# A change to a kernel

A Trainium2 kernel in raw Bass. Each change is traced through the code before it is run; then its result is given, and at the end why.

## The inputs

From the reference program:

~~~python
kernel_name = 'mk_adaln_d2_jaxref_r8_0219d5'
~~~

The reference program's inputs, by name, type and shape:

~~~text
L0_attn_x: float32 [8, 512, 128]
L0_attn_norm1_g: float32 [128]
L0_attn_norm1_b: float32 [128]
L0_attn_qkv_w: float32 [384, 128]
L0_attn_proj_w: float32 [128, 128]
L0_attn_proj_b: float32 [128]
L0_attn_norm2_g: float32 [128]
L0_attn_norm2_b: float32 [128]
L0_attn_fc1_w: float32 [512, 128]
L0_attn_fc1_b: float32 [512]
L0_attn_fc2_w: float32 [128, 512]
L0_attn_fc2_b: float32 [128]
L0_ffn_Wg: float32 [8, 128, 512]
L0_ffn_Wu: float32 [8, 128, 512]
L0_ffn_Wd: float32 [8, 512, 128]
L0_c: float32 [8, 128]
L0_wmod: float32 [128, 768]
L1_attn_Wqkv: float32 [128, 384]
L1_attn_Wout: float32 [128, 128]
L1_attn_head_scales: float32 [8]
L1_attn_head_dirs: float32 [8, 3]
L1_ffn_Wq: float32 [16, 64, 128]
L1_ffn_Wk: float32 [16, 64, 128]
L1_ffn_Wv: float32 [8, 64, 128]
L1_ffn_Ws: float32 [16, 8, 128]
L1_ffn_Wd: float32 [16, 8, 128]
L1_ffn_Wo: float32 [8, 128, 64]
L1_c: float32 [8, 128]
L1_wmod: float32 [128, 768]
~~~

## The kernel

This version passes the check below. Parts that the changes do not touch are left out, as marked.

~~~python
from contextlib import ExitStack
import concourse.bass as bass
from concourse import mybir
F32 = mybir.dt.float32
BF16 = mybir.dt.bfloat16
ALU = mybir.AluOpType
ACT = mybir.ActivationFunctionType
X_AXIS = mybir.AxisListType.X
P = 128
NB = 8
T = 512
NT = T // P
H0, D0 = 16, 8
NJ = 4
NE = 8
H1, D1 = 8, 16
HS, DS = 16, 64
NP = HS // 2
VW = DS + 1
# ... lines 20 to 28 stand in the diff
SA0, CA0, GA0, SB0, CB0, GB0, SA1, CA1, GA1, SB1, CB1, GB1 = range(12)
LNS = 6
# ... lines 31 to 38 stand in the diff
        def sb(name, shape, dt=F32):
            return ctx.enter_context(nc.sbuf_tensor(name, shape, dt))
        def sem(name, per=0):
            s = ctx.enter_context(nc.semaphore(name))
            PER[name] = per
            return s, per
        ident = sb("ident", [P, P])
        ident_bf = sb("ident_bf", [P, P], BF16)
        causal_bf = sb("causal_bf", [P, P], BF16)
        block8 = sb("block8", [P, P])
        head_of8 = sb("head_of8", [P, H0])
        head_of16 = sb("head_of16", [P, H1])
        ones_row = sb("ones_row", [1, P])
        first_wins = sb("first_wins", [P, NE])
# ... lines 53 to 56 left out
        fc2T = sb("fc2T", [P, NJ, P])
        proj_b_row = sb("proj_b_row", [1, NT, P])
        cols = sb("cols", [P, 9])
        Wg = sb("Wg", [P, NE, T])
        Wu = sb("Wu", [P, NE, T])
        Wd = sb("Wd", [P, NE, NJ, P])
        W1 = sb("W1", [P, 3 * P])
        Wout = sb("Wout", [P, P])
        WqT = sb("WqT", [P, HS * DS])
        WkT = sb("WkT", [P, HS * DS])
        WvT = sb("WvT", [P, NE * DS])
        gatesT = sb("gatesT", [P, 2 * P])
        WoT = sb("WoT", [P, NJ, P])
        mod = sb("mod", [P, NB, 12])
# ... lines 71 to 76 stand in the diff
        nrm = nrm_o1[:, 0:NT * P].rearrange("p (i c) -> p i c", i=NT)
        o1 = nrm_o1[:, :].rearrange("p (i h d) -> p i h d", i=NT, h=H1)
        stats = sb("stats", [P, NT, 6])
        mv = sb("mv", [P, NT, 2])
        pause = sb("pause", [P, 1])
        vareps = sb("vareps", [P, NT])
        rstd = sb("rstd", [P, NT])
        modA = sb("modA", [P, 12])
        modB = sb("modB", [P, 12])
        arena = sb("arena", [P, 6144])
        def part(at, shape):
# ... lines 88 to 91 left out
            v = arena[:, at:at + n]
# ... lines 93 to 111 left out
        hid = part(3584, [NJ, T])
# ... lines 113 to 128 left out
        hdB = sb("hdB", [P, T])
        gate = part(0, [2, NT, HS, NE])
        eq = part(1024, [2 * NT * HS, NE])
        cand = part(2048, [2 * NT * HS, NE])
        oh1 = part(3072, [2 * NT * HS, NE])
        oh2 = part(4096, [2 * NT * HS, NE])
# ... lines 135 to 138 left out
        mixv = sb("mixv", [P, NT, HS, NE])
        masko = sb("masko", [P, NT, HS, NE])
        maskB = sb("maskB", [P, NT, HS, NE])
        pv = sb("pv", [P, 2, NE * DS])
        prod = sb("prod", [P, 2, HS * NE * DS // NQ])
        vals = sb("vals", [P, NT, HS, VW])
        qsT = sb("qsT", [P, 2, NP, P])
        ksT = sb("ksT", [P, NP, T])
        nmax = sb("nmax", [P, 2])
        pr = sb("pr", [P, 2, T])
        prT = sb("prT", [P, 2, T])
        oa = sb("oa", [P, 2, HS, VW])
        rden = sb("rden", [P, 2, HS])
        coef = sb("coef", [P, 2, HS, NE])
        ym = sb("ym", [P, NE * DS])
        ymT = sb("ymT", [P, NJ, P])
        resg = sb("resg", [P, P])
        xout = sb("xout", [P, NT, P])
        bank = [ctx.enter_context(nc.psum_tensor(f"bank{i}", [P, T], F32)) for i in range(8)]
        F0, F1, F2, F3, S0, S1, TB, OB = bank
        def tiles(t):
            return t[:, :].rearrange("p (i c) -> p i c", i=NT)
        def wait(eng, s, b, k):
            number, offset = b
            k += offset * s[1]
            if not (isinstance(number, int) and number * s[1] + k == 0):
                eng.wait_ge(s[0], number * s[1] + k)
        small_in = sem("small_in")
        raw_in = sem("raw_in")
# ... lines 168 to 204 left out
        fc1_ps = sem("fc1_ps", NJ)
        hid_r = sem("hid_r", NJ)
# ... lines 207 to 212 left out
        gu_g = sem("gu_g", NE * NJ)
        gu_u = sem("gu_u", NE * NJ)
        silu_r = sem("silu_r", NE * NJ)
        act_r = sem("act_r", NE * NJ)
        down_ps = sem("down_ps", NE * NJ)
# ... lines 218 to 235 left out
        attT1_r = sem("attT1_r", 1)
        WoutG_r = sem("WoutG_r", 1)
        out1_ps = sem("out1_ps", 1)
        x5_r = sem("x5_r", 1)
        gate_ps = sem("gate_ps", 2)
        gate_r = sem("gate_r", 2)
        topk_v = sem("topk_v", 9)
        topk_g = sem("topk_g", 2)
        sig_e = sem("sig_e", 1)
        sig_v = sem("sig_v", 2)
        mix_g = sem("mix_g", 3)
# ... lines 247 to 261 stand in the diff
        maskB_r = sem("maskB_r", 1)
        xcopy_r = sem("xcopy_r", 1)
        o_ps = sem("o_ps", NT * NG)
# ... lines 265 to 274 stand in the diff
        stored = sem("stored", 16)
        block = ctx.enter_context(nc.Block())
        raw_qkv = part(0, [3, P])
        raw_proj = part(384, [P])
        raw_fc1 = part(512, [4, P])
        raw_fc2 = part(1024, [4, P])
        raw_wq = part(1536, [8, P])
        raw_wk = part(2560, [8, P])
        raw_wv = part(3584, [4, P])
        raw_wo = part(4096, [4, P])
        raw_gates = xin[:, 0:2, :]
        wmod = [ksT[:, 0:2, :].rearrange("p a c -> p (a c)")[:, 0:768],
                ksT[:, 2:4, :].rearrange("p a c -> p (a c)")[:, 0:768]]
        crow = [ksT[0:NB, 4, 0:P], ksT[0:NB, 5, 0:P]]
        cexp = [ksT[0:NB, 4, P:2 * P], ksT[0:NB, 5, P:2 * P]]
        crec = [ksT[0:NB, 4, 2 * P:3 * P], ksT[0:NB, 5, 2 * P:3 * P]]
        csil = [ksT[0:NB, 4, 3 * P:4 * P], ksT[0:NB, 5, 3 * P:4 * P]]
        cT = [ksT[:, 6, 0:NB], ksT[:, 6, NB:2 * NB]]
        col_rows = ksT[0:9, 6, P:2 * P]
        dirs = ksT[0:1, 7, 0:P]
        sdirs = ksT[0:1, 7, P:2 * P]
        scales = ksT[0:1, 7, 2 * P:2 * P + H1]
# ... lines 297 to 305 left out
        turns = ([(raw_qkv[:, i, :], qkvT[:, i * P:(i + 1) * P]) for i in range(3)]
# ... lines 307 to 309 left out
                 + [(raw_wq[:, i, :], WqT[:, i * P:(i + 1) * P]) for i in range(8)]
                 + [(raw_wk[:, i, :], WkT[:, i * P:(i + 1) * P]) for i in range(8)]
                 + [(raw_wv[:, i, :], WvT[:, i * P:(i + 1) * P]) for i in range(4)]
                 + [(raw_wo[:, i, :], WoT[:, i, :]) for i in range(4)]
# ... lines 314 to 316 left out
        def schedule(stages, work):
            for main, beside in work:
                total = sum(MARKS[name] for name, _ in main)
                marks = [(name, b, m) for name, b in beside for m in range(1, MARKS[name] + 1)]
# ... lines 321 to 326 left out
                for name, b in main:
                    gen = [stages[name](b), 0] if name in stages else None
                    for m in range(1, MARKS[name] + 1):
# ... lines 330 to 341 left out
        def program(eng, stages):
            def of(names, b, offset=0):
                return [(name, (b, offset)) for name in names]
            schedule(stages, [(of(FRONT_A, 0), []), (of(("experts",), 0), []),
                              (of(FRONT_B, 0) + of(FRONT_A, 1), [])])
            second = eng.alloc_register("second")
            with eng.Fori(1, NB - 1) as b:
                schedule(stages, [(of(("experts",), b), of(("values",), b, -1))])
                eng.reg_mov(second, b)
                c = eng.snap(second, min_val=1, max_val=NB - 2)
                schedule(stages, [(of(("heads",), c, -1), of(FRONT_B, c) + of(FRONT_A, c, 1))])
            last = NB - 1
# ... lines 354 to 359 stand in the diff
                             (3, a["L0_attn_norm2_b"]), (8, a["L0_attn_fc2_b"])):
                sp.dma_start(col_rows[row:row + 1, :], src.rearrange("(o p) -> o p", o=1)).then_inc(small_in[0], 16)
            sp.dma_start(col_rows[4:8, :], a["L0_attn_fc1_b"].rearrange("(j p) -> j p", p=P)).then_inc(small_in[0], 16)
            for i in range(NT):
                sp.dma_start(proj_b_row[:, i, :], a["L0_attn_proj_b"].rearrange("(o p) -> o p", o=1)).then_inc(small_in[0], 16)
            sp.dma_start(crow[0], a["L0_c"]).then_inc(small_in[0], 16)
            sp.dma_start(crow[1], a["L1_c"]).then_inc(small_in[0], 16)
            sp.dma_start(scales, a["L1_attn_head_scales"].rearrange("(o h) -> o h", o=1)).then_inc(small_in[0], 16)
            sp.wait_ge(const_g[0], 3)
            sp.dma_start(dirs.rearrange("o (h d) -> o h d", h=H1)[:, :, 0:3],
                         a["L1_attn_head_dirs"].rearrange("(o h) d -> o h d", o=1)).then_inc(small_in[0], 16)
# ... lines 371 to 390 left out
            def load(b):
                wait(sp, x3_r, b, 0)
                sp.dma_start(xin[:, :, :], a["L0_attn_x"][bass.ds(b[0] + b[1], 1), :, :].rearrange("o (i p) c -> p (o i) c", p=P)).then_inc(x_in[0], 16)
                sp.dma_start(rows0[:, :, :].rearrange("p m c -> p (m c)"), row_table[bass.ds(b[0] + b[1], 1), 0:3 * P].to_broadcast([P, 3 * P])).then_inc(x_in[0], 16)
                wait(sp, WoutG_r, b, 0)
                sp.dma_start(rows1a[:, :], row_table[bass.ds(b[0] + b[1], 1), 3 * P:4 * P].to_broadcast([P, P])).then_inc(rows1a_in[0], 16)
                yield 1
            def values(b):
                wait(sp, xout_r, b, 0)
                sp.dma_start(rows1b[:, :], row_table[bass.ds(b[0] + b[1], 1), 4 * P:5 * P].to_broadcast([P, P])).then_inc(rows1b_in[0], 16)
                yield MARKS["values"]
            def heads(b):
                yield MARKS["heads"] - 1
                wait(sp, xout_r, b, NT)
                sp.dma_start(out[bass.ds(b[0] + b[1], 1), :, :].rearrange("o (i p) c -> p (o i) c", p=P), xout[:, :, :]).then_inc(stored[0], 16)
                yield MARKS["heads"]
            program(sp, {"load": load, "values": values, "heads": heads})
            sp.wait_ge(stored[0], 16 * NB)
        @block.gpsimd
        def _(g):
# ... lines 411 to 420 left out
            g.memset(vals[:, :, :, DS:DS + 1], 1.0)
            for e in range(NE):
                g.memset(first_wins[:, e:e + 1], float(NE - e))
            g.memset(nmax[:, :], 0.0).then_inc(const_g[0], 3)
# ... lines 425 to 446 left out
            def attn0(b):
# ... lines 448 to 453 left out
                g.tensor_tensor(x2g, x2[:, :, :], rows0[:, 2:3, :].to_broadcast([P, NT, P]), ALU.mult).then_inc(x2g_r[0], 1)
# ... lines 455 to 461 left out
            def attn1(b):
# ... lines 463 to 466 left out
                g.tensor_tensor(WoutG[:, :], Wout[:, :], rows1a[:, :], ALU.mult).then_inc(WoutG_r[0], 1)
                yield A1 + N1 + 4
                rstd_of(b, 5)
                yield MARKS["attn1"]
            def gates(b):
                yield 1
                for r in range(2):
                    wait(g, topk_v, b, 2 + 5 * r)
                    g.tensor_tensor(cand, eq, first_wins[:, :].unsqueeze(1).to_broadcast([P, 2 * NT * HS, NE]), ALU.mult).then_inc(topk_g[0], 1)
# ... lines 476 to 478 left out
                half = NT * HS
                o1h = oh1[:, 0:half, :]
                o2h = oh2[:, 0:half, :]
                mixf = mixv[:, :, :, :].rearrange("p i h e -> p (i h) e")
                w1 = cand[:, 0:half, :]
                w2 = cand[:, half:2 * half, :]
                g.tensor_tensor(w1, o1h, sig[:, 0, :].unsqueeze(2).to_broadcast([P, half, NE]), ALU.mult).then_inc(mix_g[0], 1)
                g.tensor_tensor(w2, o2h, sig[:, 1, :].unsqueeze(2).to_broadcast([P, half, NE]), ALU.mult).then_inc(mix_g[0], 1)
                wait(g, mix_g, b, 2)
                g.tensor_tensor(mixf, w1, w2, ALU.add).then_inc(mix_g[0], 1)
                yield 5
            def values(b):
# ... lines 491 to 523 stand in the diff
            def transposes(dst, src, src_tiles=NT):
                for i in range(src_tiles):
                    last = pe.transpose(dst[:, i * P:(i + 1) * P], src(i), ident[:, :])
                return last
            pe.wait_ge(const_g[0], 12)
            pe.wait_ge(raw_in[0], 16 * 12)
            for n in range((NTURN + 3) // 4):
                part = turns[4 * n:4 * n + 4]
                if n >= 2:
                    pe.wait_ge(setup_v[0], n - 1)
                for i, (src, _) in enumerate(part):
# ... lines 535 to 557 left out
            def attn0(b):
# ... lines 559 to 563 left out
                for k, f in enumerate((F2, F3)):
# ... lines 565 to 576 left out
                for k, f in enumerate((F2, F3)):
# ... lines 578 to 594 left out
                for j in range(NJ + 1):
                    if j < NJ:
# ... lines 597 to 599 left out
                    if j >= 1:
                        wait(pe, hid_r, b, j)
                        last = pe.matmul(F1[:, :], fc2T[:, j - 1, :], hid[:, j - 1, :], start=(j == 1), stop=(j == NJ))
                    if j < NJ:
# ... lines 604 to 614 left out
            def experts(b):
                hbT = h1T
                n_all = NE * NJ
                wait(pe, ln_evac, b, 3)
                wait(pe, x3_r, b, 1)
                for n in range(n_all + 1):
                    if n < n_all:
                        e, j = n // NJ, n % NJ
# ... lines 623 to 628 left out
                    if n >= 1:
                        e, j = (n - 1) // NJ, (n - 1) % NJ
# ... lines 631 to 635 left out
                yield MARKS["experts"]
            def attn1(b):
# ... lines 638 to 689 left out
                yield A1 + N1 + 7
                ln_turn(b, 5, F1)
                yield MARKS["attn1"]
            def gates(b):
                wait(pe, ln_evac, b, 5)
                wait(pe, x5_r, b, 1)
                for k, f in enumerate((F0, F2)):
                    for i in range(2):
                        t = 2 * k + i
                        last = pe.matmul(f[:, i * 256:(i + 1) * 256], hdT[:, t * P:(t + 1) * P], gatesT[:, :], start=True, stop=True)
# ... lines 700 to 706 stand in the diff
                            pe.matmul((S0, S1)[i][:, :], hdT[:, i * P:(i + 1) * P], WvT[:, :], start=True, stop=True).then_inc(pv_ps[0], 1)
                    if n % NQ == 0 and n // NQ in (1, 2):
                        i = n // NQ + 1
                        wait(pe, pv_r, b, i - 1)
                        pe.matmul((S0, S1)[i % 2][:, :], hdT[:, i * P:(i + 1) * P], WvT[:, :], start=True, stop=True).then_inc(pv_ps[0], 1)
                    if n % 4 == 2:
                        p = n // 4
                        if p == 0:
                            wait(pe, hdB_r, b, 1)
                            wait(pe, resg_r, b, 0)
                            wait(pe, oa_r, b, 0)
                        if p >= 2:
                            wait(pe, ks_r, b, p - 1)
                        pe.matmul((TB, OB)[p % 2][:, :], WkT[:, p * P:(p + 1) * P], hdB[:, :], start=True, stop=True).then_inc(k_ps[0], 1)
                    yield n + 1
# ... lines 722 to 769 stand in the diff
                        for j in range(NT):
# ... lines 771 to 780 stand in the diff
        def _(s):
            s.wait_ge(small_in[0], 16 * 16)
            for l in range(2):
                s.activation(cexp[l], crow[l], ACT.Exp, scale=-1.0).then_inc(const_v[0], 1)
            s.wait_ge(setup_done[0], 1)
            def ln_out(b, n, dst, src, scale, bias):
                wait(s, ln_T, b, n)
                s.activation(dst, src, ACT.Identity, scale=scale, bias=bias).then_inc(ln_evac[0], 1)
            def attn0(b):
                yield 3
# ... lines 791 to 793 left out
                s.activation(qexp, qmin, ACT.Exp).then_inc(eexp_r[0], 1)
                for k in range(2):
                    wait(s, emin_r, b, 2 + k)
                    s.activation(kexp[:, 2 * k:2 * k + 2, :], kmin[:, 2 * k:2 * k + 2, :], ACT.Exp).then_inc(eexp_r[0], 1)
                    s.activation(v0[:, 2 * k:2 * k + 2, 0:P], (F2, F3)[k][:, :].rearrange("p (i c) -> p i c", i=2)[:, :, P:2 * P], ACT.Copy).then_inc(v0_r[0], 1)
                yield 11
                wait(s, att0_T, b, 1)
                s.activation(attT[:, :], F1[:, :], ACT.Copy).then_inc(attT0_r[0], 1)
# ... lines 802 to 804 left out
                for j in range(NJ):
                    wait(s, fc1_ps, b, j + 1)
                    s.activation(hid[:, j, :], (F2, F3)[j % 2][:, :], ACT.Gelu, bias=cols[:, 4 + j:5 + j]).then_inc(hid_r[0], 1)
# ... lines 808 to 814 left out
            def experts(b):
                for n in range(NE * NJ):
# ... lines 817 to 821 left out
                yield MARKS["experts"]
            def attn1(b):
# ... lines 824 to 827 left out
                s.activation(q1T[:, :], F0[:, :], ACT.Copy).then_inc(q1_r[0], 1)
                wait(s, qkv1_ps, b, 3)
                s.activation(v1[:, :, :, 0:D1], F3[:, :].rearrange("p (i h d) -> p i h d", i=NT, h=H1), ACT.Copy).then_inc(v1_r[0], 1)
                wait(s, k1_r, b, 1)
                for h in range(H1):
                    s.activation(k1z[:, h, :], k1T, ACT.Copy, scale=head_of16[:, h:h + 1]).then_inc(k1z_r[0], 1)
                    yield 4 if h < 4 else A1
                for n in range(N1 + 1):
                    if n < N1:
# ... lines 837 to 840 left out
                        s.activation(p1[:, n % 2, 0:w], (F0, F2)[n % 2][:, 0:w], ACT.Exp, bias=nmax1[:, n % 2:n % 2 + 1]).then_inc(p1_r[0], 1)
                    if n >= 1:
# ... lines 843 to 845 left out
                        s.activation(p1T[:, m % 2, 0:w], F3[:, 0:w], ACT.Copy).then_inc(p1T_r[0], 1)
# ... lines 847 to 849 left out
                s.activation(attT[:, :], F0[:, :], ACT.Copy).then_inc(attT1_r[0], 1)
# ... lines 851 to 853 left out
                yield MARKS["attn1"]
            def gates(b):
                for k, f in enumerate((F0, F2)):
                    wait(s, gate_ps, b, k + 1)
                    for i in range(2):
                        last = s.activation(gate[:, :, 2 * k + i, :, :].rearrange("p g h e -> p g (h e)"),
                                            f[:, i * 256:(i + 1) * 256].rearrange("p (g c) -> p g c", g=2), ACT.Copy)
                    last.then_inc(gate_r[0], 1)
                yield 3
                wait(s, topk_v, b, 6)
# ... lines 864 to 879 stand in the diff
                        s.activation(maskB[:, :, :, :].rearrange("p i h e -> p (i h e)"), masko[:, :, :, :].rearrange("p i h e -> p (i h e)"), ACT.Copy).then_inc(maskB_r[0], 1)
                    if n == NQ * NT // 2:
                        wait(s, stored, b, 0)
# ... lines 883 to 913 stand in the diff
        def _(v):
            v.wait_ge(small_in[0], 16 * 16)
            v.wait_ge(const_v[0], 2)
            for l in range(2):
                v.tensor_scalar(cexp[l], cexp[l], 1.0, None, ALU.add)
            v.tensor_tensor(sdirs.rearrange("o (h d) -> o h d", h=H1), dirs.rearrange("o (h d) -> o h d", h=H1),
                            scales.unsqueeze(2).to_broadcast([1, H1, D1]), ALU.mult).then_inc(const_v[0], 3)
            v.wait_ge(const_v[0], 5)
            for l in range(2):
                last = v.reciprocal(crec[l], cexp[l])
            last.then_inc(const_v[0], 2)
            v.wait_ge(const_v[0], 7)
            for l in range(2):
                last = v.tensor_tensor(csil[l], crow[l], crec[l], ALU.mult)
            last.then_inc(const_v[0], 2)
            for n in range((NTURN + 3) // 4):
                part = turns[4 * n:4 * n + 4]
                v.wait_ge(setup_pe[0], n + 1)
                for i, (_, dst) in enumerate(part):
                    src = bank[n % 2][:, i * P:(i + 1) * P]
                    if 12 <= 4 * n + i < 20:
                        last = v.tensor_scalar(dst, src, DS ** -0.5, None, ALU.mult)
# ... lines 936 to 940 left out
            v.tensor_copy(ksT[:, 6, 0:2 * NB], bank[2][:, 0:2 * NB])
            v.tensor_copy(cols[:, :], bank[2][:, 2 * NB:2 * NB + 9])
            v.wait_ge(const_g[0], 12)
            v.tensor_tensor(bias_m, bank[3][:, 0:P], block16, ALU.mult).then_inc(setup_v[0], 1)
            v.wait_ge(setup_v[0], n + 1)
            v.scalar_tensor_tensor(out=bias_m, in0=ident[:, :], scalar=D1 ** -0.5, in1=bias_m, op0=ALU.mult, op1=ALU.add).then_inc(setup_v[0], 1)
# ... lines 947 to 950 left out
            def floor_gate(g, s, w, k):
                v.tensor_scalar(s, g, 0.0, 2.0, ALU.is_ge, ALU.mult).then_inc(setup_v[0], 1)
# ... lines 953 to 955 left out
                v.tensor_tensor(w, g, s, ALU.mult).then_inc(setup_v[0], 1)
# ... lines 957 to 959 left out
                v.tensor_tensor(g, w, s, ALU.mult).then_inc(setup_v[0], 1)
# ... lines 961 to 989 left out
            def norm_of(b, n, src):
                wait(v, ln_rstd, b, n + 1)
                for i in range(NT):
                    last = v.tensor_scalar(nrm[:, i, :], src[:, i, :], mv[:, i, 0:1], rstd[:, i:i + 1], ALU.subtract, ALU.mult)
                last.then_inc(ln_n[0], 1)
            def attn0(b):
                wait(v, x5_r, b, 0)
                v.tensor_scalar(modA[:, :], mod[:, bass.ds(b[0] + b[1], 1), :].rearrange("p o m -> p (o m)"), 1.0, None, ALU.mult).then_inc(modA_r[0], 1)
# ... lines 998 to 1002 left out
                wait(v, mix_g, b, 0)
                v.tensor_tensor(h0m, nrm[:, :, :], rows0[:, 1:2, :].to_broadcast([P, NT, P]), ALU.mult).then_inc(h0m_r[0], 1)
                wait(v, h0m_r, b, 1)
                v.tensor_tensor(h0[:, :, :], h0m, rows0[:, 0:1, :].to_broadcast([P, NT, P]), ALU.add).then_inc(h0_r[0], 1)
# ... lines 1007 to 1027 left out
                v.tensor_tensor(kv[:, 0:P], F0[:, 0:P], block8[:, :], ALU.mult)
                v.tensor_scalar(kv[:, P:P + H0], head_of8[:, :], F0[:, P:P + 1], None, ALU.mult).then_inc(kv_r[0], 1)
# ... lines 1030 to 1038 left out
                for t in range(NT):
                    last = v.tensor_tensor(att[:, t, :].rearrange("p (h d) -> p h d", h=H0),
                                           nview[t // 2][:, t % 2, 0:P].rearrange("p (h d) -> p h d", h=H0),
                                           rden0[:, t, :].unsqueeze(2).to_broadcast([P, H0, D0]), ALU.mult)
# ... lines 1043 to 1052 left out
                v.tensor_scalar(yS, F1[:, :], cols[:, 8:9], modA[:, GA0:GA0 + 1], ALU.add, ALU.mult).then_inc(y0_r[0], 1)
# ... lines 1054 to 1058 left out
            def moe_in(b):
                wait(v, ln_evac, b, 0)
                v.tensor_scalar(modB[:, :], mod[:, bass.ds(b[0] + b[1], 1), :].rearrange("p o m -> p (o m)"), 1.0, None, ALU.mult).then_inc(modB_r[0], 1)
# ... lines 1062 to 1066 left out
            def experts(b):
                for n in range(NE * NJ):
# ... lines 1069 to 1072 left out
                    v.tensor_tensor(act[:, n % 2, :], (F2, F3)[n % 2][:, :], silu[:, n % 2, :], ALU.mult).then_inc(act_r[0], 1)
                    yield n + 1
                wait(v, down_ps, b, NE * NJ)
                v.tensor_scalar(yS, F1[:, :], modB[:, GB0:GB0 + 1], None, ALU.mult).then_inc(y1_r[0], 1)
                yield NE * NJ + 1
                wait(v, y1_T, b, 1)
                v.tensor_tensor(x4[:, :, :], tiles(F0), x3[:, :, :], ALU.add).then_inc(x4_r[0], 1)
                yield MARKS["experts"]
            def attn1(b):
# ... lines 1082 to 1089 left out
                for n in range(N1 + 2):
# ... lines 1091 to 1094 left out
                    if n < N1:
# ... lines 1096 to 1099 left out
                        v.tensor_reduce(nmax1[:, n % 2:n % 2 + 1], (F0, F2)[n % 2][:, 0:w], X_AXIS, ALU.max, negate=True).then_inc(nmax1_r[0], 1)
# ... lines 1101 to 1106 left out
                v.tensor_tensor(att[:, :, :].rearrange("p i (h d) -> p i h d", h=H1), o1[:, :, :, 0:D1],
                                rden1[:, :, :].unsqueeze(3).to_broadcast([P, NT, H1, D1]), ALU.mult).then_inc(att1_r[0], 1)
# ... lines 1109 to 1116 left out
                yield MARKS["attn1"]
            def gates(b):
                g = gate.rearrange("p g i h e -> p (g i h) e")
                n = 2 * NT * HS
                half = NT * HS
                def wide(t):
                    return t.unsqueeze(2).to_broadcast([P, n, NE])
                yield 1
                wait(v, gate_r, b, 2)
                v.tensor_reduce(top[:, 0, :], g, X_AXIS, ALU.max).then_inc(topk_v[0], 1)
                for r in range(2):
# ... lines 1128 to 1133 left out
                    v.tensor_reduce(pick[:, :], cand, X_AXIS, ALU.max).then_inc(topk_v[0], 1)
                    wait(v, topk_v, b, k + 3)
                    v.tensor_tensor(one, cand, wide(pick[:, :]), ALU.is_equal).then_inc(topk_v[0], 1)
                    if r == 0:
                        wait(v, topk_v, b, 4)
                        v.scalar_tensor_tensor(out=g, in0=oh1, scalar=-BIG, in1=g, op0=ALU.mult, op1=ALU.add).then_inc(topk_v[0], 1)
                        wait(v, topk_v, b, 5)
                        v.tensor_reduce(top[:, 1, :], g, X_AXIS, ALU.max).then_inc(topk_v[0], 1)
                        yield 3
                wait(v, sig_e, b, 1)
                v.tensor_scalar(sigd[:, :, :], sigd[:, :, :], 1.0, None, ALU.add).then_inc(sig_v[0], 1)
                wait(v, sig_v, b, 1)
                v.reciprocal(sig[:, :, :], sigd[:, :, :]).then_inc(sig_v[0], 1)
                wait(v, topk_v, b, 9)
                wait(v, maskB_r, b, 0)
# ... lines 1149 to 1157 stand in the diff
                        wait(v, k_ps, b, p + 1)
                        v.tensor_copy(ksT[:, p, :], (TB, OB)[p % 2][:, :]).then_inc(ks_r[0], 1)
# ... lines 1160 to 1208 stand in the diff
         'L0_attn_norm2_g', 'L0_attn_norm2_b', 'L0_attn_fc1_w', 'L0_attn_fc1_b', 'L0_attn_fc2_w', 'L0_attn_fc2_b',
         'L0_ffn_Wg', 'L0_ffn_Wu', 'L0_ffn_Wd', 'L0_c', 'L0_wmod', 'L1_attn_Wqkv', 'L1_attn_Wout',
         'L1_attn_head_scales', 'L1_attn_head_dirs', 'L1_ffn_Wq', 'L1_ffn_Wk', 'L1_ffn_Wv', 'L1_ffn_Ws', 'L1_ffn_Wd',
         'L1_ffn_Wo', 'L1_c', 'L1_wmod']
def kernel(**inputs):
    import numpy as _np
    import concourse.bacc as _bacc
    from concourse import mybir as _mybir
    from concourse.bass_utils import run_bass_kernel_spmd as _run
    nc = _bacc.Bacc("TRN2", target_bir_lowering=False, num_devices=1)
    arrays, aps = {}, {}
    for name in NAMES:
        x = _np.ascontiguousarray(inputs[name])
        arrays[f"in_{name}"] = x
        aps[name] = nc.dram_tensor(f"in_{name}", x.shape, _mybir.dt.from_np(x.dtype), kind="ExternalInput").ap()
    out = nc.dram_tensor("out_0", (NB, T, P), F32, kind="ExternalOutput").ap()
    row_table = nc.dram_tensor("row_table", (NB, 5 * P), F32, kind="Internal").ap()
# ... lines 1226 to 1228 left out
~~~

## The check

Each version is built for the chip and then run in the instruction-level simulator with its race detector on. The run must end, and the outputs must be finite and agree with the reference within bounds. A version can fail by a data race, a semaphore race, a deadlock, NaN or inf, wrong values, a read of memory that it has not written, or a refusal by the build. The simulator fills memory that was never written with NaN and refuses most reads of bytes that still belong to an earlier tile.

## Change 1, to the kernel above

~~~diff
--- before.py
+++ after.py
@@ -20,9 +20,11 @@
 NQ = 8
 GROUP = 4
 NG = HS // GROUP
-QUERIES_AT = 10
-PIECES_AT = 4
-MIXED_AT = 13
+QUERIES_AT = (8, 11)
+PIECES_AT = 3
+PIECES_BY = 2
+MIXED_AT = 18
+VALUES_V, OUTPUTS_V = 3, 4
 EPS_LN, EPS_ATTN = 1e-5, 1e-6
 BIG = 3.0e38
 MASKED = -1.0e30
@@ -31,8 +33,39 @@
 N1, N2 = NT * H1, NT * HS
 A1 = 5
 MARKS = {"load": 1, "attn0": 24, "moe_in": 3, "experts": NE * NJ + 2, "attn1": A1 + N1 + 2 + 6, "gates": 5,
-         "values": NQ * NT, "heads": N2 + 2 + NQ + 2}
+         "values": NQ * NT}
 PER = {}
+def by_pool(n, every):
+    return n - n // every
+def head_steps():
+    steps = [("queries", 0), ("queries", 1)]
+    for m in range(N2):
+        i, h = m // HS, m % HS
+        if i < NT - 1 and h in QUERIES_AT:
+            steps.append(("queries", 2 * (i + 1) + QUERIES_AT.index(h)))
+        if m >= HS + MIXED_AT and (m - MIXED_AT) % HS == 0:
+            steps.append(("mixed", (m - MIXED_AT) // HS - 1))
+        steps.append(("head", m))
+    steps += [("rest", 0), ("mixed", NT - 2)] + [("rest", 0)] * (NQ + 1) + [("mixed", NT - 1)]
+    at = {step: k for k, step in enumerate(steps)}
+    last = at["head", N2 - 1]
+    pieces = {}
+    for n in range(NQ * NT):
+        i, q = n // NQ, n % NQ
+        m = (i + 1) * HS + PIECES_AT + PIECES_BY * q
+        if i == NT - 1:
+            k = last + 4 + q
+        else:
+            k = at["head", m] if m < N2 else last + 1
+        pieces[k] = n
+    return steps, pieces
+HEAD_STEPS, PIECE_AT = head_steps()
+PIECE_STEP = {n: k for k, n in PIECE_AT.items()}
+TURN = [sum(kind != "rest" for kind, _ in HEAD_STEPS[:k + 1]) for k in range(len(HEAD_STEPS))]
+NTURNS = TURN[-1]
+MARKS["heads"] = len(HEAD_STEPS) + 3
+def step_of(k):
+    return (*HEAD_STEPS[k], TURN[k]) if 0 <= k < len(HEAD_STEPS) else ("rest", 0, 0)
 def build(nc, a, row_table, out):
     ctx = ExitStack()
     with ctx:
@@ -71,6 +104,7 @@
         rows0 = sb("rows0", [P, 3, P])
         rows1a = sb("rows1a", [P, P])
         rows1b = sb("rows1b", [P, P])
+        RES = GROUP * VW
         HQ = HS // NQ
         xin = sb("xin", [P, NT, P])
         nrm_o1 = sb("nrm_o1", [P, NT * H1 * (D1 + 1)])
@@ -247,15 +281,14 @@
         masko_r = sem("masko_r", 1)
         pv_ps = sem("pv_ps", NT)
         pv_r = sem("pv_r", NT)
-        vprod_r = sem("vprod_r", NQ * NT)
+        vprod_r = sem("vprod_r", by_pool(NQ * NT, VALUES_V))
+        vprod_v = sem("vprod_v", NQ * NT // VALUES_V)
         vals_r = sem("vals_r", NQ * NT)
         k_ps = sem("k_ps", NP)
-        q_ps = sem("q_ps", 2 * NT)
-        qs_r = sem("qs_r", 2 * NT)
         ks_r = sem("ks_r", NP)
-        s_ps = sem("s_ps", N2)
+        s_ps = sem("s_ps", NTURNS)
+        s_out = sem("s_out", NTURNS)
         nmax_r = sem("nmax_r", N2)
-        p_r = sem("p_r", N2)
         p_T = sem("p_T", N2)
         pT_r = [sem("pT_even", N2 // 2), sem("pT_odd", N2 // 2)]
         hdB_r = sem("hdB_r", 1)
@@ -265,10 +298,9 @@
         oa_r = sem("oa_r", NT * NG)
         rden_r = sem("rden_r", NT)
         coef_r = sem("coef_r", NT)
-        oprod_r = sem("oprod_r", NQ * NT)
+        oprod_r = sem("oprod_r", by_pool(NQ * NT, OUTPUTS_V))
+        oprod_v = sem("oprod_v", NQ * NT // OUTPUTS_V)
         ym_r = sem("ym_r", NQ * NT)
-        ym_T = sem("ym_T", NT)
-        ymT_r = sem("ymT_r", NT)
         res_ps = sem("res_ps", NT)
         resg_r = sem("resg_r", NT)
         xout_r = sem("xout_r", NT)
@@ -354,6 +386,16 @@
             schedule(stages, [(of(("experts",), last), of(("values",), last - 1)),
                               (of(("heads",), last - 1), of(FRONT_B, last)),
                               (of(("values",), last), []), (of(("heads",), last), [])])
+        def value_piece(n):
+            i, q = n // NQ, n % NQ
+            return (prod[:, n % 2, :].rearrange("p (h d e) -> p h d e", h=HQ, e=NE),
+                    pv[:, i % 2, :].rearrange("p (e d) -> p d e", e=NE).unsqueeze(1).to_broadcast([P, HQ, DS, NE]),
+                    mixv[:, i, HQ * q:HQ * q + HQ, :].unsqueeze(2).to_broadcast([P, HQ, DS, NE]))
+        def output_piece(n):
+            i, q = n // NQ, n % NQ
+            return (prod[:, n % 2, :].rearrange("p (d h) -> p d h", h=HS),
+                    oa[:, i % 2, :, 0:DS].rearrange("p h d -> p d h"),
+                    coef[:, i % 2, :, q].unsqueeze(1).to_broadcast([P, DS, HS]))
         @block.sync
         def _(sp):
             for row, src in ((0, a["L0_attn_norm1_g"]), (1, a["L0_attn_norm1_b"]), (2, a["L0_attn_norm2_g"]),
@@ -491,33 +533,27 @@
                 wait(g, mix_g, b, 3)
                 wait(g, ym_r, b, 0)
                 for n in range(NQ * NT):
-                    i, q = n // NQ, n % NQ
-                    wait(g, pv_r, b, i + 1)
-                    if n >= 2:
-                        wait(g, vals_r, b, n - 1)
-                    o = prod[:, n % 2, :].rearrange("p (h d e) -> p h d e", h=HQ, e=NE)
-                    x0 = pv[:, i % 2, :].rearrange("p (e d) -> p d e", e=NE).unsqueeze(1).to_broadcast([P, HQ, DS, NE])
-                    x1 = mixv[:, i, HQ * q:HQ * q + HQ, :].unsqueeze(2).to_broadcast([P, HQ, DS, NE])
-                    g.tensor_tensor(o, x0, x1, ALU.mult).then_inc(vprod_r[0], 1)
+                    if (n + 1) % VALUES_V:
+                        wait(g, pv_r, b, n // NQ + 1)
+                        if n >= 2:
+                            wait(g, vals_r, b, n - 1)
+                        g.tensor_tensor(*value_piece(n), ALU.mult).then_inc(vprod_r[0], 1)
                     yield n + 1
             def heads(b):
                 wait(g, vals_r, b, NQ * NT)
                 wait(g, maskB_r, b, 1)
                 for i in range(NT):
-                    start = (i + 1) * HS + PIECES_AT if i < NT - 1 else N2 + 2
-                    yield start - 1
+                    yield PIECE_STEP[NQ * i] - 2
                     wait(g, rden_r, b, i + 1)
                     g.tensor_tensor(coef[:, i % 2, :, :], maskB[:, i, :, :], rden[:, i % 2, :].unsqueeze(2).to_broadcast([P, HS, NE]), ALU.mult).then_inc(coef_r[0], 1)
                     wait(g, coef_r, b, i + 1)
                     for q in range(NQ):
                         n = NQ * i + q
-                        if n >= 2:
-                            wait(g, ym_r, b, n - 1)
-                        o = prod[:, n % 2, :].rearrange("p (d h) -> p d h", h=HS)
-                        x0 = oa[:, i % 2, :, 0:DS].rearrange("p h d -> p d h")
-                        x1 = coef[:, i % 2, :, q].unsqueeze(1).to_broadcast([P, DS, HS])
-                        g.tensor_tensor(o, x0, x1, ALU.mult).then_inc(oprod_r[0], 1)
-                        yield start + q
+                        if (n + 1) % OUTPUTS_V:
+                            if n >= 2:
+                                wait(g, ym_r, b, n - 1)
+                            g.tensor_tensor(*output_piece(n), ALU.mult).then_inc(oprod_r[0], 1)
+                        yield PIECE_STEP[n] - 1
             program(g, {"attn0": attn0, "moe_in": moe_in, "attn1": attn1, "gates": gates, "values": values, "heads": heads})
         @block.tensor
         def _(pe):
@@ -700,7 +736,7 @@
                     last.then_inc(gate_ps[0], 1)
                 yield 5
             def values(b):
-                wait(pe, p_r, b, 0)
+                wait(pe, s_out, b, 0)
                 for n in range(NQ * NT):
                     if n == 0:
                         for i in range(2):
@@ -722,48 +758,35 @@
             def heads(b):
                 wait(pe, ks_r, b, NP)
                 wait(pe, pv_r, b, NT)
-                def queries(i, before):
-                    for half in range(2):
-                        if half:
-                            wait(pe, qs_r, b, 2 * i + 1)
-                        elif before is not None:
-                            wait(pe, pT_r[before % 2], b, before // 2 + 1)
-                        for p in range(4 * half, 4 * half + 4):
-                            last = pe.matmul(TB[:, (p % 4) * P:(p % 4 + 1) * P], WqT[:, p * P:(p + 1) * P], hdB[:, i * P:(i + 1) * P], start=True, stop=True)
-                        last.then_inc(q_ps[0], 1)
-                    wait(pe, qs_r, b, 2 * i + 2)
-                def mixed_out(i, before):
-                    wait(pe, ym_r, b, NQ * (i + 1))
-                    wait(pe, pT_r[before % 2], b, before // 2 + 1)
-                    transposes(TB, lambda j: ym[:, j * P:(j + 1) * P]).then_inc(ym_T[0], 1)
-                    wait(pe, ymT_r, b, i + 1)
-                    for j in range(NJ):
-                        last = pe.matmul(TB[:, 0:P], ymT[:, j, :], WoT[:, j, :], start=(j == 0), stop=(j == NJ - 1))
-                    last.then_inc(res_ps[0], 1)
-                    wait(pe, resg_r, b, i + 1)
-                queries(0, None)
-                for n in range(N2 + 2):
-                    if n % HS == MIXED_AT and n > HS:
-                        mixed_out(n // HS - 1, n - 2)
-                    if n < N2:
-                        i, h = n // HS, n % HS
+                for k in range(len(HEAD_STEPS) + 3):
+                    kind, x, turn = step_of(k)
+                    bank_k = (S0, S1)[turn % 2]
+                    if kind != "rest" and turn > 2:
+                        wait(pe, s_out, b, turn - 2)
+                    if kind == "queries":
+                        for p in range(4):
+                            last = pe.matmul(bank_k[:, p * P:(p + 1) * P], WqT[:, (4 * (x % 2) + p) * P:(4 * (x % 2) + p + 1) * P], hdB[:, (x // 2) * P:(x // 2 + 1) * P], start=True, stop=True)
+                        last.then_inc(s_ps[0], 1)
+                    if kind == "head":
+                        i, h = x // HS, x % HS
                         r = 64 * (h % 2)
-                        if n >= 2:
-                            wait(pe, p_r, b, n - 1)
-                        pe.matmul((S0, S1)[n % 2][:, :], qsT[r:r + DS, i % 2, h // 2, :], ksT[r:r + DS, h // 2, :], start=True, stop=True).then_inc(s_ps[0], 1)
-                    if n % HS == QUERIES_AT and n < N2 - HS:
-                        queries(n // HS + 1, n - 2)
-                    if 1 <= n <= N2:
-                        m = n - 1
-                        wait(pe, p_r, b, m + 1)
+                        if h == 0:
+                            wait(pe, s_out, b, TURN[HEAD_STEPS.index(("queries", 2 * i + 1))])
+                        pe.matmul(bank_k[:, :], qsT[r:r + DS, i % 2, h // 2, :], ksT[r:r + DS, h // 2, :], start=True, stop=True).then_inc(s_ps[0], 1)
+                    if kind == "mixed":
+                        wait(pe, ym_r, b, NQ * (x + 1))
+                        transposes(bank_k, lambda j: ym[:, j * P:(j + 1) * P]).then_inc(s_ps[0], 1)
+                    kind, m, turn = step_of(k - 1)
+                    if kind == "head":
+                        wait(pe, s_out, b, turn)
                         if m >= 1:
                             wait(pe, pT_r[(m - 1) % 2], b, (m - 1) // 2 + 1)
                         transposes(TB, lambda j: pr[:, m % 2, j * P:(j + 1) * P]).then_inc(p_T[0], 1)
-                    if n == 2:
-                        wait(pe, vals_r, b, NQ * NT)
-                    if n >= 2:
-                        m = n - 2
+                    kind, m, turn = step_of(k - 2)
+                    if kind == "head":
                         i, h = m // HS, m % HS
+                        if m == 0:
+                            wait(pe, vals_r, b, NQ * NT)
                         if h % GROUP == 0 and m >= GROUP:
                             wait(pe, oa_r, b, m // GROUP)
                         wait(pe, pT_r[m % 2], b, m // 2 + 1)
@@ -771,10 +794,14 @@
                             last = pe.matmul(OB[:, (h % GROUP) * VW:(h % GROUP + 1) * VW], prT[:, m % 2, j * P:(j + 1) * P], vals[:, j, h, :], start=(j == 0), stop=(j == NT - 1))
                         if h % GROUP == GROUP - 1:
                             last.then_inc(o_ps[0], 1)
-                    yield n + 1
-                yield N2 + 2 + NQ
-                mixed_out(NT - 1, N2 - 1)
-                yield MARKS["heads"]
+                    if kind == "mixed":
+                        wait(pe, s_out, b, turn)
+                        if m >= 1:
+                            wait(pe, resg_r, b, m)
+                        for j in range(NJ):
+                            last = pe.matmul(OB[:, RES:RES + P], ymT[:, j, :], WoT[:, j, :], start=(j == 0), stop=(j == NJ - 1))
+                        last.then_inc(res_ps[0], 1)
+                    yield k + 1
             program(pe, {"attn0": attn0, "moe_in": moe_in, "experts": experts, "attn1": attn1, "gates": gates,
                       "values": values, "heads": heads})
         @block.scalar
@@ -864,16 +891,16 @@
                 s.activation(sigd[:, :, :], top[:, :, 0:NT * HS], ACT.Exp, scale=-1.0).then_inc(sig_e[0], 1)
                 yield 5
             def values(b):
-                wait(s, vprod_r, b, 0)
+                wait(s, vals_r, b, 0)
                 for n in range(NQ * NT):
                     if n % NQ == 0:
                         for i in (0, 1) if n == 0 else (n // NQ + 1,) if n // NQ < NT - 1 else ():
                             wait(s, pv_ps, b, i + 1)
                             if i >= 2:
-                                wait(s, vprod_r, b, NQ * (i - 1))
+                                wait(s, vals_r, b, NQ * (i - 1))
                             s.activation(pv[:, i % 2, :], (S0, S1)[i % 2][:, :], ACT.Copy).then_inc(pv_r[0], 1)
                     if n == 0:
-                        wait(s, q_ps, b, 0)
+                        wait(s, s_ps, b, 0)
                         s.activation(hdB[:, :], hdT[:, :], ACT.Copy).then_inc(hdB_r[0], 1)
                         wait(s, coef_r, b, 0)
                         wait(s, masko_r, b, 1)
@@ -883,31 +910,25 @@
                         s.activation(xout[:, :, :], x5[:, :, :], ACT.Copy).then_inc(xcopy_r[0], 1)
                     yield n + 1
             def heads(b):
-                def queries(i):
-                    for half in range(2):
-                        wait(s, q_ps, b, 2 * i + half + 1)
-                        s.activation(qsT[:, i % 2, 4 * half:4 * half + 4, :].rearrange("p a t -> p (a t)"), TB[:, :], ACT.Copy).then_inc(qs_r[0], 1)
-                def mixed(i):
-                    wait(s, ym_T, b, i + 1)
-                    s.activation(ymT[:, :, :].rearrange("p j t -> p (j t)"), TB[:, :], ACT.Copy).then_inc(ymT_r[0], 1)
-                queries(0)
-                for n in range(N2 + 2):
-                    if n % HS == MIXED_AT and n > HS:
-                        mixed(n // HS - 1)
-                    if n % HS == QUERIES_AT and n < N2 - HS:
-                        queries(n // HS + 1)
-                    if n < N2:
-                        wait(s, nmax_r, b, n + 1)
-                        if n >= 2:
-                            wait(s, p_T, b, n - 1)
-                        s.activation(pr[:, n % 2, :], (S0, S1)[n % 2][:, :], ACT.Exp, bias=nmax[:, n % 2:n % 2 + 1]).then_inc(p_r[0], 1)
-                    if 1 <= n <= N2 and (n - 1) % 2:
-                        wait(s, p_T, b, n)
+                for k in range(len(HEAD_STEPS) + 3):
+                    kind, x, turn = step_of(k)
+                    bank_k = (S0, S1)[turn % 2]
+                    if kind == "queries":
+                        wait(s, s_ps, b, turn)
+                        s.activation(qsT[:, x // 2 % 2, 4 * (x % 2):4 * (x % 2) + 4, :].rearrange("p a t -> p (a t)"), bank_k[:, :], ACT.Copy).then_inc(s_out[0], 1)
+                    if kind == "head":
+                        wait(s, nmax_r, b, x + 1)
+                        if x >= 2:
+                            wait(s, p_T, b, x - 1)
+                        s.activation(pr[:, x % 2, :], bank_k[:, :], ACT.Exp, bias=nmax[:, x % 2:x % 2 + 1]).then_inc(s_out[0], 1)
+                    if kind == "mixed":
+                        wait(s, s_ps, b, turn)
+                        s.activation(ymT[:, :, :].rearrange("p j t -> p (j t)"), bank_k[:, :], ACT.Copy).then_inc(s_out[0], 1)
+                    kind, m, _ = step_of(k - 1)
+                    if kind == "head" and m % 2:
+                        wait(s, p_T, b, m + 1)
                         s.activation(prT[:, 1, :], TB[:, :], ACT.Copy).then_inc(pT_r[1][0], 1)
-                    yield n + 1
-                yield N2 + 2 + NQ
-                mixed(NT - 1)
-                yield MARKS["heads"]
+                    yield k + 1
             program(s, {"attn0": attn0, "moe_in": moe_in, "experts": experts, "attn1": attn1, "gates": gates,
                      "values": values, "heads": heads})
         @block.vector
@@ -1149,9 +1170,16 @@
                 v.tensor_tensor(masko[:, :, :, :].rearrange("p i h e -> p (i h) e"), oh1[:, half:n, :], oh2[:, half:n, :], ALU.add).then_inc(masko_r[0], 1)
                 yield 5
             def values(b):
+                wait(v, mix_g, b, 3)
                 for n in range(NQ * NT):
                     i, q = n // NQ, n % NQ
-                    wait(v, vprod_r, b, n + 1)
+                    if (n + 1) % VALUES_V:
+                        wait(v, vprod_r, b, by_pool(n + 1, VALUES_V))
+                    else:
+                        wait(v, pv_r, b, i + 1)
+                        wait(v, vals_r, b, n - 1)
+                        v.tensor_tensor(*value_piece(n), ALU.mult).then_inc(vprod_v[0], 1)
+                        wait(v, vprod_v, b, (n + 1) // VALUES_V)
                     v.tensor_reduce(vals[:, i, HQ * q:HQ * q + HQ, 0:DS], prod[:, n % 2, :].rearrange("p (h d e) -> p h d e", h=HQ, e=NE), X_AXIS, ALU.add).then_inc(vals_r[0], 1)
                     if n % 4 == 3:
                         p = n // 4
@@ -1160,49 +1188,50 @@
                     yield n + 1
             def heads(b):
                 def piece(n):
-                    wait(v, oprod_r, b, n + 1)
+                    if (n + 1) % OUTPUTS_V:
+                        wait(v, oprod_r, b, by_pool(n + 1, OUTPUTS_V))
+                    else:
+                        wait(v, ym_r, b, n - 1)
+                        v.tensor_tensor(*output_piece(n), ALU.mult).then_inc(oprod_v[0], 1)
+                        wait(v, oprod_v, b, (n + 1) // OUTPUTS_V)
                     if n % NQ == 0:
-                        wait(v, ym_T, b, n // NQ)
+                        wait(v, s_ps, b, TURN[HEAD_STEPS.index(("mixed", n // NQ - 1))] if n else 0)
                     v.tensor_reduce(ym[:, (n % NQ) * DS:(n % NQ + 1) * DS], prod[:, n % 2, :].rearrange("p (d h) -> p d h", h=HS), X_AXIS, ALU.add).then_inc(ym_r[0], 1)
                 def out_tile(i):
                     wait(v, res_ps, b, i + 1)
-                    v.tensor_tensor(resg[:, :], TB[:, 0:P], rows1b[:, :], ALU.mult).then_inc(resg_r[0], 1)
+                    v.tensor_tensor(resg[:, :], OB[:, RES:RES + P], rows1b[:, :], ALU.mult).then_inc(resg_r[0], 1)
                     wait(v, resg_r, b, i + 1)
                     v.tensor_tensor(xout[:, i, :], resg[:, :], xout[:, i, :], ALU.add).then_inc(xout_r[0], 1)
                 def collect(c):
                     wait(v, o_ps, b, c + 1)
                     i = c // NG
                     if c % NG == 0 and i >= 2:
-                        wait(v, oprod_r, b, NQ * (i - 1))
+                        wait(v, ym_r, b, NQ * (i - 1))
                     v.tensor_copy(oa[:, i % 2, GROUP * (c % NG):GROUP * (c % NG + 1), :].rearrange("p h d -> p (h d)"), OB[:, 0:GROUP * VW]).then_inc(oa_r[0], 1)
                     if c % NG == NG - 1:
                         wait(v, oa_r, b, c + 1)
                         v.reciprocal(rden[:, i % 2, :], oa[:, i % 2, :, DS]).then_inc(rden_r[0], 1)
                 wait(v, rows1b_in, b, 16)
                 wait(v, xcopy_r, b, 1)
-                for n in range(N2 + 2):
-                    if n > GROUP and n % GROUP == 2:
-                        collect(n // GROUP - 1)
-                    if n % HS == MIXED_AT and n > HS:
-                        out_tile(n // HS - 1)
-                    if n < N2:
-                        wait(v, s_ps, b, n + 1)
-                        if n >= 2:
-                            wait(v, p_r, b, n - 1)
-                        v.tensor_reduce(nmax[:, n % 2:n % 2 + 1], (S0, S1)[n % 2][:, :], X_AXIS, ALU.max, negate=True).then_inc(nmax_r[0], 1)
-                    if 1 <= n <= N2 and (n - 1) % 2 == 0:
-                        wait(v, p_T, b, n)
+                for k in range(len(HEAD_STEPS) + 3):
+                    kind, m, _ = step_of(k - 3)
+                    if kind == "head" and m % GROUP == GROUP - 1:
+                        collect(m // GROUP)
+                    if kind == "mixed":
+                        out_tile(m)
+                    kind, m, turn = step_of(k)
+                    if kind == "head":
+                        wait(v, s_ps, b, turn)
+                        if m >= 2:
+                            wait(v, s_out, b, TURN[HEAD_STEPS.index(("head", m - 2))])
+                        v.tensor_reduce(nmax[:, m % 2:m % 2 + 1], (S0, S1)[turn % 2][:, :], X_AXIS, ALU.max, negate=True).then_inc(nmax_r[0], 1)
+                    kind, m, _ = step_of(k - 1)
+                    if kind == "head" and m % 2 == 0:
+                        wait(v, p_T, b, m + 1)
                         v.tensor_copy(prT[:, 0, :], TB[:, :]).then_inc(pT_r[0][0], 1)
-                    if n > HS and PIECES_AT < n % HS + 1 <= PIECES_AT + NQ:
-                        piece(NQ * (n // HS - 1) + n % HS - PIECES_AT)
-                    if n == N2 + 1:
-                        collect(NT * NG - 1)
-                    yield n + 1
-                for q in range(NQ):
-                    piece(NQ * (NT - 1) + q)
-                    yield N2 + 3 + q
-                out_tile(NT - 1)
-                yield MARKS["heads"]
+                    if k in PIECE_AT:
+                        piece(PIECE_AT[k])
+                    yield k + 1
             program(v, {"attn0": attn0, "moe_in": moe_in, "experts": experts, "attn1": attn1, "gates": gates,
                      "values": values, "heads": heads})
 NAMES = ['L0_attn_x', 'L0_attn_norm1_g', 'L0_attn_norm1_b', 'L0_attn_qkv_w', 'L0_attn_proj_w', 'L0_attn_proj_b',
~~~

### Trace

**1. Diff in order.**
- Constants: QUERIES_AT (8, 11), PIECES_AT 3, PIECES_BY 2, MIXED_AT 18, VALUES_V 3, OUTPUTS_V 4.
- `head_steps()` builds one step list. `TURN` numbers the non-rest steps; a turn uses `(S0, S1)[turn % 2]`.
- RES = GROUP * VW = 260.
- Semaphores: `q_ps`, `qs_r`, `p_r`, `ym_T`, `ymT_r` go; `s_out`, `vprod_v`, `oprod_v` come; `s_ps` now counts turns.
- `value_piece` and `output_piece` are shared operand builders.
- GpSimd: skips every third value product and every fourth output product; new yields.
- TensorE: queries and ym transposes move to S0/S1; the result matmul moves from TB to `OB[:, RES:RES + P]`.
- ScalarE: evacuates every turn with `s_out`.
- VectorE: makes the skipped products; `out_tile` reads OB; `collect` moves to k-3.

**2. Step list in numbers.** Queries 0 and 1 are k=0 and 1. Further queries come before heads 8, 11, 24, 27, 40 and 43, mixed 0 before head 34, mixed 1 before head 50. Head 0 is k=2, head 15 k=19, head 31 k=37, head 33 k=39, mixed 0 k=40, head 34 k=41, head 35 k=42, head 36 k=43, head 63 k=73. Then rest 74, mixed 2 at 75, nine rests 76 to 84, mixed 3 at 85. The list has 86 steps, so MARKS is 89. Turns: 8 queries + 64 heads + 4 mixed = 76, matching `NTURNS`.

**3. Piece steps.** Tile 0 falls at heads 19, 21, ..., 33; tile 1 at 35 to 49; tile 2 at 51 to 63, with its last at k=74; tile 3 at k=77 to 84. Each mixed step follows its eighth piece: 39 before 40, 74 before 75, 84 before 85. No two pieces share a k.

**4. Product counts.** `by_pool(32, 3)` is 22 and `vprod_v` 10; `by_pool(32, 4)` is 24 and `oprod_v` 8. GpSimd increments exactly the two `by_pool` counts. For value n=2, VectorE writes prod slot 0 after `wait(v, vals_r, b, n - 1)` = 1, so piece 0 has been reduced. Pool's n=4 waits `vals_r` 3. The VectorE product is followed by its own semaphore wait before the reduce, which matters because the DRAIN does not make a same-engine read-after-write safe. mixv is closed by `wait(v, mix_g, b, 3)`. Both product inputs are full-partition SBUF tensors.

**5. Does ScalarE overwrite pv while VectorE multiplies?** Its wait is now `vals_r` at NQ*(i-1), which covers products by both engines.

**6. Output products.** n=3 on VectorE needs coef. The earlier wait on `oprod_r` for n=0 follows `coef_r` on GpSimd. oa was waited through `oa_r` in `collect`. Slot 1 waits `ym_r` 2. Coef slot 0 is rewritten for tile 2 after GpSimd has waited `ym_r` 13, past piece 7. oa slot reuse waits `ym_r` 8 or 16, reached at heads 33 and 49, before the matching collects. These orders hold.

**7. S banks.** Turn t waits `s_out` t-2. For a head, VectorE reads the bank, then `nmax_r` admits the exponential, then `s_out`. Queries and mixed turns have only ScalarE as reader. On the next batch `wait(pe, s_out, b, 0)` covers all earlier turns. nmax reuse waits `s_out` of head m-2. pr reuse waits `p_T` of m-2, and prT reuse follows TensorE's in-order completion.

**8. TB, qsT, ymT, ym.** Transposes of head m wait for the copy of m-1. Queries for tile i+1 write the slot last read for tile i-1. ymT is read only after `s_out` of its turn. ym is rewritten at piece 8 only after `s_ps` of mixed 0.

**9. Can the interleaving with the front stages deadlock?** GpSimd's coef 0 follows yield 21, so it lies in mark 22, while `collect(3)` is VectorE step k=22, mark 23. Tile 3 shows the same: GpSimd mark 76, VectorE mark 77. Tiles 1 and 2 land in equal marks (41 and 60). A cycle would need VectorE's side work at mark 22 or 76 to depend on GpSimd's side work of the same mark. The front-stage order, the schedule loop and most of attn0 are left out. In attn1, GpSimd's visible yield jumps to A1+N1+4, which suggests nothing for it near mark 22. The tile 3 case stays open; no deadlock is shown.

**10. OB accumulation flags.** Columns 260 to 387 fit in 512. Each PV group and the result group is four consecutive matmuls on one queue, so a `start` clears the bits of finished groups only. Values are unharmed by that.

**11. Is OB ordered between TensorE and VectorE as a bank?** The Trainium skill's PSUM page says a TensorE write and a VectorE read of one bank and quadrant at once collide, even at disjoint columns, and asks for guards by bank. Mixed 0 is k=40. TensorE at k=42 writes OB 260:388 and increments `res_ps`. VectorE at k=43 runs `out_tile(0)`: `wait(v, res_ps, b, i + 1)`, then reads `OB[:, RES:RES + P]`.

TensorE at k=43 issues the head 36 scores, transposes head 35, then handles k-2 = 41, head 34: h=2, so `h % GROUP == 0` is false and no `oa_r` wait is made. Its waits are `s_out` of heads 34 and 35 and `pT_r[0]` for head 34, whose copy VectorE makes at k=42, before `out_tile(0)`. It then writes OB 130:195. No wait on `resg_r` stands before that write; the only one is `if m >= 1: wait(pe, resg_r, b, m)` in the mixed branch. So the read and the write are unordered in one bank, all quadrants. Mixed 1 repeats it with head 50.

**12. The reverse direction.** `collect(15)` reads OB 0:260 at VectorE k=76. TensorE at k=77 writes OB 260:388 for mixed 2 after `s_out` and `resg_r` 2. The chain to that `s_out` passes through piece 23 at k=74, not through `collect(15)`. No `oa_r` 16 wait exists there, a second unordered pair. The removed `mixed_out` ended with `wait(pe, resg_r, b, i + 1)`, which had held TensorE off the bank during the read.

**13. Weighing.** Bytes are disjoint and arithmetic stays right, so a detector going by bytes would let this through; one going by banks reports it. The missing order is plain in printed lines and recurs in every batch. The deadlock of step 9 rests on unseen lines. Forecast: a PSUM bank conflict on OB between the `out_tile` read and the next head's PV matmul.

Verdict before the run: it fails with a data race (chance of passing: 27 in 100).

### Result

The version failed with a data race.

~~~text
PsumBankConflict: PSUM bank conflict (core 0): PE WRITE(bank7) and the earlier DVE READ(bank7) both use PSUM bank 7, partitions 0-31, and nothing orders them: the earlier instruction is DVE instruction #577 and engine PE is only synchronized with DVE instructions through #575.
Prior Instruction I-10091 : DVE TensorTensor wait:S[res_ps]>=R[DVE_tmp_10088] out=[dt.float32@resg_set:[[128, 128], [1, 128]]] in=[dt.float32@bank7_set+260:[[512, 128], [1, 128]], dt.float32@rows1b_set:[[128, 128], [1, 128]]] op=AluOpType.mult  update:S[resg_r]++1
Current Instruction I-3076 :  PE Matmult wait:S[pT_even]>=R[PE_tmp_3068] out=[dt.float32@bank7_set+130:[[512, 128], [1, 65]]] in=[dt.float32@vals_set+130:[[4160, 128], [1, 65]], dt.float32@prT_set:[[1024, 128], [1, 128]]] start_tensor_calc=True stop_tensor_calc=False tile_size=(128, 128) tile_position=(0, 0) 
~~~

## Trying a fix

Step 11 found it: DVE #577 reads `bank7_set+260` and updates `resg_r`; the PE write at `+130`, waiting on `pT_even`, is head 34's and knows DVE only through #575. PE needs `resg_r` there, at head 50 too, and `oa_r` 16 before mixed 2, step 12's pair.

~~~diff
--- before.py
+++ after.py
@@ -788,4 +788,6 @@
                         if m == 0:
                             wait(pe, vals_r, b, NQ * NT)
+                        if m >= HS + MIXED_AT and (m - MIXED_AT) % HS == 0:
+                            wait(pe, resg_r, b, (m - MIXED_AT) // HS)
                         if h % GROUP == 0 and m >= GROUP:
                             wait(pe, oa_r, b, m // GROUP)
@@ -799,4 +801,6 @@
                         if m >= 1:
                             wait(pe, resg_r, b, m)
+                        if m == NT - 2:
+                            wait(pe, oa_r, b, NT * NG)
                         for j in range(NJ):
                             last = pe.matmul(OB[:, RES:RES + P], ymT[:, j, :], WoT[:, j, :], start=(j == 0), stop=(j == NJ - 1))
~~~

Heads 34 and 50 now wait for `resg_r` 1 and 2, and mixed 2 waits for `oa_r` 16, so every OB read in `heads` precedes the next write. VectorE reaches each awaited read at TensorE's step or earlier, needing only TensorE work already issued, so a new deadlock looks unlikely. The equal or early marks of step 9 rest on unseen lines and may still hide a second fault. Chance of passing: 82 in 100.

The patched version passed the check.

The pass confirms that the two hunks together clear the conflict on OB. It does not prove the `oa_r` hunk, which no run tested alone, and the patched version was not run on a chip. The patch cures the fault and keeps the change whole; it holds TensorE's next write to OB behind those reads. "is head 34's" is only likely: head 50 has the same offset and `pT_even`. The forecast's deadlock doubt rested on left-out lines.

## Why change 1 failed

The deciding rule is the Trainium skill's PSUM page: a TensorE write and a VectorE read of one bank and quadrant at the same time collide even at disjoint columns. A chip that overlaps them raises an error, and the read mostly returns wrong data. Before the change the result sat in TB, and `mixed_out` ended with `wait(pe, resg_r, b, i + 1)` before any further write there.

The trace in hindsight. The forecast was right, and step 11 decided it with the exact pair.

Step 11's "the only one is" the mixed-branch wait is false: TensorE's `values` also has `wait(pe, resg_r, b, 0)`, which asks only for the previous batches' reads and protects nothing here. Step 12's remark that the old wait "had held TensorE off the bank" is false of OB, the bank which that step is about: the old wait guarded the read of TB.

Step 12's second pair (`collect(15)` at k=76 against the result write at k=77) is unordered by the printed lines of the failing version; no run reported it, and the patched version orders it.

Step 9 rested on left-out lines. The patched version keeps the same steps and marks, and its pass shows that they do not deadlock in the check.

To carry over. When a matmul output is moved into free columns of a PSUM bank that another group uses, check that each read of either region is ordered against the TensorE writes before and after it that touch the same quadrants anywhere in that bank, since disjoint columns do not prevent a collision.
